# A change to a kernel

A Trainium2 kernel in Tile for eight cores. Each change is traced through the code before it is run; then its result is given, and at the end why.

## The inputs

The reference program's inputs, by name, type and shape, before any split over the cores:

~~~text
L0_attn_hidden_states: bfloat16 [4, 1024, 256]
L0_attn_queries: bfloat16 [4, 64, 256]
L0_attn_combiners: bfloat16 [4, 256, 64]
L0_ffn_W1: bfloat16 [8, 256, 1024]
L0_ffn_b1: bfloat16 [8, 1024]
L0_ffn_W2: bfloat16 [8, 1024, 256]
L0_ffn_b2: bfloat16 [8, 256]
L0_ffn_Wr: bfloat16 [256, 8]
L0_ffn_br: bfloat16 [8]
L0_c: bfloat16 [4, 256]
L0_wmod: bfloat16 [256, 1536]
L1_attn_w0: bfloat16 [256, 1024]
L1_attn_w1: bfloat16 [1024, 256]
L1_attn_w2: bfloat16 [256, 1024]
L1_ffn_router_w: bfloat16 [8, 256]
L1_ffn_expert_weights: bfloat16 [8, 256, 256]
L1_c: bfloat16 [4, 256]
L1_wmod: bfloat16 [256, 1536]
~~~

## The kernel

This version passes the check below. Parts that the changes do not touch are left out, as marked.

~~~python
import concourse.bass as bass
from concourse import mybir
from concourse.libnrt import get_dma_mask_from_physical, logical_to_physical_core_id
BF = mybir.dt.bfloat16
F32 = mybir.dt.float32
ALU = mybir.AluOpType
ACT = mybir.ActivationFunctionType
AX = mybir.AxisListType
GROUPS = [list(range(8))]
CAP = 56
def input_shard_spec():
    b = ("core_a", "core_b")
    return {
        "L0_attn_hidden_states": (b, None, None),
        "L0_c": (b, None),
        "L1_c": (b, None),
    }
def kernel(tc, ins, outs):
    nc = tc.nc
    with tc.sbuf_pool(name="flag", bufs=1) as fp:
        ok = fp.tile([128, 1], mybir.dt.int32, name="ok")
        with tc.sbuf_pool(name="cst", bufs=1) as cp, tc.sbuf_pool(name="wk", bufs=2) as wk, tc.psum_pool(
# ... lines 23 to 32 left out
def _emit(tc, nc, ins, outs, cp, wk, pp, ok):
    V, S, T, P, SY = nc.vector, nc.scalar, nc.tensor, nc.gpsimd, nc.sync
    def ct(shape, dt, name, tag=None):
        return cp.tile(shape, dt, name=name, tag=tag or name)
    def wt(shape, dt, name, bufs=2):
        return wk.tile(shape, dt, name=name, bufs=bufs)
    PS = {"w": 3, "y": 1, "acc": 2, "sm": 2}
    def ps(tag, shape, dt=F32):
        return pp.tile(shape, dt, name=f"ps_{tag}", tag=tag, bufs=PS[tag])
    def bc(ap, dims, shape):
        for d in dims:
            ap = ap.unsqueeze(d)
        return ap.to_broadcast(shape)
    x_in = ins["L0_attn_hidden_states"]
    pid = SY.partition_id()
    own = (pid % 2) * 512
    x_all = ct([128, 8, 256], BF, "x_all")
    SY.dma_start(x_all[:, 0:4, :], x_in[0, bass.ds(own, 512), :].rearrange("(n p) f -> p n f", p=128))
    SY.dma_start(x_all[:, 4:8, :], x_in[0, bass.ds(512 - own, 512), :].rearrange("(n p) f -> p n f", p=128))
    c_row = ct([4, 128], BF, "c_row")
    S.dma_start(c_row[0:2, :], ins["L0_c"][:, :].rearrange("o (k p) -> (o k) p", p=128))
# ... lines 54 to 62 left out
    SY.dma_start(wmod[0][:, :, 768:1536], wm0[:, :, 768:1536])
    wr0 = ct([128, 2, 8], BF, "wr0")
    SY.dma_start(wr0[:], ins["L0_ffn_Wr"][:, :].rearrange("(k p) e -> p k e", p=128))
    br0 = ct([1, 8], BF, "br0")
    SY.dma_start(br0[:], ins["L0_ffn_br"][:].rearrange("(o e) -> o e", o=1))
    b1r = ct([64, 128], BF, "b1r")
    SY.dma_start(b1r[:], ins["L0_ffn_b1"][:, :].rearrange("e (f p) -> (e f) p", p=128))
    b2 = ct([8, 256], BF, "b2")
    SY.dma_start(b2[:], ins["L0_ffn_b2"][:, :])
    rw1 = ct([8, 256], BF, "rw1")
    SY.dma_start(rw1[:], ins["L1_ffn_router_w"][:, :])
# ... lines 74 to 89 left out
    EW = ct([128, 2, 8, 256], BF, "EW")
    for k in range(2):
        SY.dma_start(EW[:, k], ins["L1_ffn_expert_weights"][:, k * 128 : (k + 1) * 128, :].rearrange("e p d -> p e d"))
    ones = ct([128, 128], BF, "ones")
    V.memset(ones[:], 1.0)
    scr = ct([128, 2], F32, "scr")
    S.activation(scr[:, 0:1], ones[:, 0:1], ACT.Silu)
    onesf = ct([128, 128], F32, "onesf")
    V.memset(onesf[:], 1.0)
    ident = ct([128, 128], BF, "ident")
    P.affine_select(out=ident[:], in_=ones[:], compare_op=ALU.is_equal, fill=0.0, base=0, pattern=[[-1, 128]], channel_multiplier=1)
    mhalf = ct([128, 4], F32, "mhalf")
    P.memset(mhalf[:], -0.5)
# ... lines 103 to 110 left out
    def late_consts():
        P.iota(iota_i[:], pattern=[[1, 64]], base=0, channel_multiplier=0)
        P.tensor_copy(iota8[:], iota_i[:, 0:8])
        P.tensor_scalar(iotas[:], iota_i[:], 1.0, None, op0=ALU.add)
        P.memset(iotas[:, CAP:64], -1.0)
        P.affine_select(out=triu[:], in_=ones[:], compare_op=ALU.is_ge, fill=0.0, base=0, pattern=[[1, 128]], channel_multiplier=-1)
    def later_consts():
        P.tensor_scalar(nident[:], ident[:], -1.0, None, op0=ALU.mult)
        P.memset(PT[:], 1.0)
        P.memset(sel[:], 1.0)
        P.affine_select(out=sel[:], in_=sel[:], compare_op=ALU.is_equal, fill=0.0, base=0, pattern=[[-1, 8], [0, 128]], channel_multiplier=1)
# ... lines 122 to 127 left out
    PT = ct([128, 8], F32, "PT")
# ... lines 129 to 136 left out
    cs = ct([128, 4], BF, "cs")
    col = [ct([128, 6, 2], F32, f"col{L}") for L in range(2)]
    gbc = [ct([128, 2, 256], F32, f"gbc{L}") for L in range(2)]
    QT = ct([128, 2, 256], BF, "QT")
    QD = ct([128, 2, 256], BF, "QD")
# ... lines 142 to 157 left out
    def mods_mm(L, v0, tag):
        pc = ps(tag, [128, 3, 2])
        for v_ in range(3):
            for ch in range(2):
                o = (v0 + v_) * 256 + ch * 128
                for k in range(2):
                    T.matmul(pc[:, v_, ch : ch + 1], wmod[L][:, k, o : o + 128], cs[:, 2 * L + k : 2 * L + k + 1], start=k == 0, stop=k == 1)
        return pc
    def mods_col(L, v0, pc):
        c = col[L]
        V.tensor_copy(c[:, v0 : v0 + 3, :], pc[:])
        V.tensor_scalar(c[:, v0 + 1, :], c[:, v0 + 1, :], 1.0, None, op0=ALU.add)
        g = c[:, v0 + 2, :]
        sg = wt([128, 2], F32, "sg")
        ab = wt([128, 2], F32, "ab")
        V.tensor_scalar(sg[:], g, 0.0, 2.0, op0=ALU.is_ge, op1=ALU.mult)
        V.scalar_tensor_tensor(ab[:], g, -1.0, g, op0=ALU.mult, op1=ALU.max)
        V.tensor_scalar(ab[:], ab[:], 0.25, None, op0=ALU.max)
        V.scalar_tensor_tensor(g, sg[:], -1.0, ab[:], op0=ALU.add, op1=ALU.mult)
    def gate_diag(L, v0):
        dg = wt([128, 2, 128], F32, "dg")
        for ch in range(2):
            P.tensor_scalar(dg[:, ch, :], ident[:], col[L][:, v0 + 2, ch : ch + 1], None, op0=ALU.mult)
        return dg
    def gate_bc(dg, lhs, dst, tag):
        pg = ps(tag, [128, 256])
        T.matmul(pg[:], lhs[:], dg[:].rearrange("p a b -> p (a b)"), start=True, stop=True)
        S.copy(dst, pg[:])
    def stats(i, src):
        V.bn_stats(st[:, i, :], src)
    def lnorm1(i, eng):
        dst, src = xn[:, i, :, 0:128], x_all[:, i, :].rearrange("p (c f) -> p c f", c=2)
        if eng == "s":
            S.activation(dst, src, ACT.Identity, bias=nma[:, i : i + 1], scale=ra[:, i : i + 1])
        else:
            V.tensor_scalar(dst, src, ra[:, i : i + 1], nma[:, i : i + 1], op0=ALU.mult, op1=ALU.add)
    pst = ps("sm", [128, 4], BF)
    T.transpose(pst[:], c_row[:], ident[0:4, 0:4])
    S.activation(cs[:], pst[:], ACT.Silu)
    for g in range(2):
        gs = slice(4 * g, 4 * g + 4)
        for i in range(4 * g, 4 * g + 4):
            V.bn_stats(st[:, i, :], x_all[:, i, :])
        for i in range(4 * g, 4 * g + 4):
            V.bn_aggr(mv[:, i, :], st[:, i, :])
        V.tensor_scalar(ve[:, gs], mv[:, gs, 1], 1e-5, None, op0=ALU.add)
        P.tensor_tensor(ra[:, gs], ve[:, gs], mhalf[:], op=ALU.pow)
    pc = mods_mm(0, 0, "y")
    pq = []
    for kc in range(2):
        p_ = ps("w", [128, 2, 128], BF)
        for ac in range(2):
            T.transpose(p_[:, ac, :], q_sb[:, ac, kc * 128 : (kc + 1) * 128], ident[:])
        S.copy(QT[:, kc, :], p_[:].rearrange("p a b -> p (a b)"))
    V.scalar_tensor_tensor(nma[:, 0:4], mv[:, 0:4, 0], -1.0, ra[:, 0:4], op0=ALU.mult, op1=ALU.mult)
    lnorm1(0, "v")
    lnorm1(1, "s")
    lnorm1(2, "v")
    mods_col(0, 0, pc)
    sa0, D0 = col[0][:, 0, :], col[0][:, 1, :]
    for kc in range(2):
        P.tensor_scalar(sab[:, kc, :], bdm[:], sa0[:, kc : kc + 1], None, op0=ALU.mult)
    for kc in range(2):
        P.tensor_scalar(Qs[:, kc, :], QT[:, kc, :], sa0[:, kc : kc + 1], None, op0=ALU.mult)
    late_consts()
    lnorm1(3, "s")
    V.scalar_tensor_tensor(nma[:, 4:8], mv[:, 4:8, 0], -1.0, ra[:, 4:8], op0=ALU.mult, op1=ALU.mult)
    lnorm1(4, "v")
    lnorm1(5, "v")
    lnorm1(6, "s")
    lnorm1(7, "v")
    for kc in range(2):
        V.tensor_scalar(cmD[:, kc, :], cmb[:, kc].rearrange("p a h -> p (a h)"), D0[:, kc : kc + 1], None, op0=ALU.mult)
    for ch in range(2):
        V.tensor_scalar(QD[:, ch, :], QT[:, ch, :], D0[:, ch : ch + 1], None, op0=ALU.mult)
    V.tensor_scalar(Ssa[:], sa0, 1024.0, None, op0=ALU.mult)
    gs = [ps("w", [128, 129]) for _ in range(2)]
    pts = [ps("acc", [128, 512], BF) for _ in range(2)]
    for i in (0, 2, 1, 3, 4, 5, 7, 6):
        for ch in range(2):
            T.matmul(gs[ch][:], xn[:, i, ch, 0:128], xn[:, i, ch, 0:129], start=i == 0, stop=i == 6)
            if i < 4:
                T.transpose(pts[ch][:, i * 128 : (i + 1) * 128], xn[:, i, ch, 0:128], ident[:])
    S.activation(hT[:, 1, :], pts[1][:], ACT.Identity, bias=sa0[:, 1:2], scale=D0[:, 1:2])
    for ch in range(2):
        S.copy(scol[:, ch : ch + 1], gs[ch][:, 128:129])
        V.tensor_tensor(Gb[:, ch, :], gs[ch][:, 0:128], bdm[:], op=ALU.mult)
        S.activation(sbd[:, ch, :], bdm[:], ACT.Copy, scale=scol[:, ch : ch + 1])
    for ch in range(2):
        V.scalar_tensor_tensor(v[:, ch : ch + 1], scol[:, ch : ch + 1], D0[:, ch : ch + 1], Ssa[:, ch : ch + 1], op0=ALU.mult, op1=ALU.add)
    pP1 = ps("w", [128, 2, 256])
    pP2 = ps("y", [128, 2, 256])
    pr1 = ps("sm", [128, 2, 256])
    for ch in range(2):
        T.matmul(pr1[:, ch, :], sab[:, ch, :], cmb[:, ch].rearrange("p a h -> p (a h)"), start=True, stop=True)
    for ch in range(2):
        T.matmul(pP1[:, ch, :], Gb[:, ch, :], cmD[:, ch, :], start=True, stop=True)
    for ch in range(2):
        T.matmul(pP2[:, ch, :], sbd[:, ch, :], cmD[:, ch, :], start=True, stop=True)
    pc = mods_mm(0, 3, "sm")
    S.copy(r1[:], pr1[:])
    dg = wt([128, 2, 128], F32, "dg")
    for ch in range(2):
        S.activation(dg[:, ch, :], ident[:], ACT.Copy, scale=col[0][:, 2, ch : ch + 1])
    V.tensor_copy(P1[:], pP1[:])
    for ch in range(2):
        V.tensor_scalar(Qv[:, ch, :], QT[:, ch, :], v[:, ch : ch + 1], None, op0=ALU.mult)
    gate_bc(dg, bdf, gm[:], "w")
    V.tensor_copy(P2[:], pP2[:])
    V.tensor_scalar(hT[:, 0, :], pts[0][:], D0[:, 0:1], sa0[:, 0:1], op0=ALU.mult, op1=ALU.add)
    sb0, Db0 = col[0][:, 3, :], col[0][:, 4, :]
    Wrm = ct([128, 2, 8], BF, "Wrm")
    sbb = ct([128, 2, 128], BF, "sbb")
    mods_col(0, 3, pc)
    dgb = gate_diag(0, 3)
    pas = [ps("acc", [128, 512]) for _ in range(2)]
    for h in range(2):
        T.matmul(pas[h][:], ident[:], x_all[:, 2 * h : 2 * h + 2, :].rearrange("p n f -> p (n f)"), start=True, stop=False, skip_group_check=True)
    pms = []
    for pr_ in range(2):
        pm = ps("w", [128, 128])
        pms.append(pm)
        sl = slice(pr_ * 128, (pr_ + 1) * 128)
        n = 0
        for l_, r_ in ((QD, P1), (Qs, P2), (Qv, r1)):
            for ch in range(2):
                T.matmul(pm[:], l_[:, ch, sl], r_[:, ch, sl], start=n == 0, stop=n == 5)
                n += 1
        V.tensor_tensor(Mb[:, pr_, :], pm[:], gm[:, sl], op=ALU.mult)
    for i in range(4):
        dst = pas[i // 2][:, (i % 2) * 256 : (i % 2) * 256 + 256]
        for ch in range(2):
            T.matmul(dst[:, ch * 128 : (ch + 1) * 128], hT[:, ch, i * 128 : (i + 1) * 128], Mb[:, ch, :], start=False, stop=True, skip_group_check=True)
    for k in range(2):
        V.tensor_scalar(sbb[:, k, :], ones[:], sb0[:, k : k + 1], None, op0=ALU.mult)
        V.tensor_scalar(Wrm[:, k, :], wr0[:, k, :], Db0[:, k : k + 1], None, op0=ALU.mult)
    def warm(n, tag):
        pd = ps(tag, [128, 512])
        for _ in range(n):
            T.matmul(pd[:], ident[:], x_warm, start=True, stop=True)
    x_warm = x_all[:, 0:2, :].rearrange("p n f -> p (n f)")
    def ln_stats(srcs, key):
        st_ = wt([128, 2, 6], F32, "st" + key)
        mv_ = wt([128, 2, 2], F32, "mv" + key)
        return st_, mv_
    def ln_rs(mv_, key):
        ve_ = wt([128, 2], F32, "ve" + key)
        V.tensor_scalar(ve_[:], mv_[:, :, 1], 1e-5, None, op0=ALU.add)
        r_ = wt([128, 2], F32, "r" + key)
        P.tensor_tensor(r_[:], ve_[:], mhalf[:, 0:2], op=ALU.pow)
        return r_
    def ln_apply(srcs, mv_, r_, xdst, key):
        nm = wt([128, 2], F32, "nm" + key)
        V.scalar_tensor_tensor(nm[:], mv_[:, :, 0], -1.0, r_[:], op0=ALU.mult, op1=ALU.mult)
        V.tensor_scalar(xdst[:, 0, :], srcs[0], r_[:, 0:1], nm[:, 0:1], op0=ALU.mult, op1=ALU.add)
        S.activation(xdst[:, 1, :], srcs[1], ACT.Identity, bias=nm[:, 1:2], scale=r_[:, 1:2])
    def ln_pre(srcs, key):
        st_, mv_ = ln_stats(srcs, key)
        for i in range(2):
            V.bn_stats(st_[:, i, :], srcs[i])
        for i in range(2):
            V.bn_aggr(mv_[:, i, :], st_[:, i, :])
        return mv_, ln_rs(mv_, key)
    def tr_half(xsrc):
        pts_ = []
        for ch in range(2):
            pt = ps("sm", [128, 256], BF)
            for t in range(2):
                T.transpose(pt[:, t * 128 : (t + 1) * 128], xsrc[:, t, ch * 128 : (ch + 1) * 128], ident[:])
            pts_.append(pt)
        return pts_
    def mod_half(pt, hT_, D, s):
        V.tensor_scalar(hT_[:, 0, :], pt[0][:], D[:, 0:1], s[:, 0:1], op0=ALU.mult, op1=ALU.add)
        S.activation(hT_[:, 1, :], pt[1][:], ACT.Identity, bias=s[:, 1:2], scale=D[:, 1:2])
    def top2(lg, name):
        mx = wt([128, 2, 8], F32, "mx" + name)
        ix = wt([128, 2, 8], mybir.dt.uint32, "ix" + name)
        for i in range(2):
            V.max(mx[:, i, :], lg[:, i, :])
        for i in range(2):
            V.max_index(ix[:, i, :], mx[:, i, :], lg[:, i, :])
        oh = wt([128, 2, 2, 8], F32, "oh" + name)
        V.tensor_tensor(oh[:], bc(iota8[:], [1, 1], [128, 2, 2, 8]), bc(ix[:, :, 0:2], [3], [128, 2, 2, 8]), op=ALU.is_equal)
        return mx, [oh[:, :, 0, :], oh[:, :, 1, :]]
    gb0 = gbc[0][:, 1, :]
    brb = ct([128, 8], F32, "brb")
    b1T = ct([128, 64], F32, "b1T")
    b2g = ct([8, 256], BF, "b2g")
    hidb = [ct([128, 8, 2, 64], BF, f"hid{i}") for i in range(3)]
    mxc = ct([128, 2], F32, "mxc")
    xh1 = [ct([128, 2, 256], BF, f"xn1_{h}") for h in range(2)]
    pass_src = [[pas[h][:, t * 256 : t * 256 + 256] for t in range(2)] for h in range(2)]
    moe_in = [None, None]
    pbr = ps("sm", [128, 8])
    for k in range(2):
        T.matmul(pbr[:], sbb[:, k, :], wr0[:, k, :], start=k == 0, stop=False)
    T.matmul(pbr[:], ones[0:1, :], br0[:], start=False, stop=True)
    pb1 = ps("sm", [128, 64], BF)
    T.transpose(pb1[:], b1r[:], ident[0:64, 0:64])
    pgb = ps("y", [128, 256])
    T.matmul(pgb[:], onesf[:], dgb[:].rearrange("p a b -> p (a b)"), start=True, stop=True)
    warm(6, "w")
    lna = [ln_pre(pass_src[0], "b"), None]
    S.copy(x1[:, 0:2, :].rearrange("p n f -> p (n f)"), pas[0][:])
    lna[1] = ln_pre(pass_src[1], "b")
    ln_apply([x1[:, 0, :], x1[:, 1, :]], *lna[0], xh1[0], "b")
    V.tensor_copy(brb[:], pbr[:])
    S.copy(gb0, pgb[:])
    for hb in hidb:
        P.memset(hb[:, :, :, CAP:64], 0.0)
    P.tensor_tensor(b2g[:], b2[:], gb0[0:8, :], op=ALU.mult)
    def prep0(h):
        xh = xh1[h]
        wtag = "sm" if h else "w"
        pt = tr_half(xh)
        xT = wt([128, 2, 256], BF, "xT", bufs=1)
        V.tensor_copy(xT[:, 0, :], pt[0][:])
        S.copy(xT[:, 1, :], pt[1][:])
        yield
        pl = ps("sm", [128, 2, 8])
        for t in range(2):
            for k in range(2):
                T.matmul(pl[:, t, :], xT[:, k, t * 128 : (t + 1) * 128], Wrm[:, k, :], start=k == 0, stop=k == 1)
        yield
        lg = wt([128, 2, 8], F32, "lg")
        V.tensor_tensor(lg[:], pl[:], bc(brb[:], [1], [128, 2, 8]), op=ALU.add)
        mx, oh = top2(lg, "0")
        mask = wt([128, 2, 8], BF, "mask")
        V.tensor_tensor(mask[:], oh[0], oh[1], op=ALU.add)
        if h:
            yield
        pcu = ps("sm", [128, 2, 8])
        T.matmul(pcu[:], triu[:], mask[:], start=True, stop=True)
        d = wt([128, 2], F32, "d")
        V.tensor_tensor(d[:], mx[:, :, 1], mx[:, :, 0], op=ALU.subtract)
        S.activation(d[:], d[:], ACT.Tanh, scale=0.5)
        yield
        cm = ct([128, 2, 8], F32, f"cm{h}")
        V.tensor_tensor(cm[:], pcu[:], mask[:], op=ALU.mult)
        Sm = ct([128, 8, 2, 64], BF, f"Sm{h}")
        for t in range(2):
            V.tensor_tensor(Sm[:, :, t, :], bc(iotas[:], [1], [128, 8, 64]), bc(cm[:, t, :], [2], [128, 8, 64]), op=ALU.is_equal)
            if h:
                yield
        xs = ct([128, 2, 8, 2, CAP], BF, f"xs{h}")
        for t in range(2):
            for ch in range(2):
                px = ps("y" if h == 0 and t == 1 and ch == 1 else wtag, [128, 8, CAP])
                T.matmul(px[:], xh[:, t, ch * 128 : (ch + 1) * 128], Sm[:, :, t, 0:CAP], start=True, stop=True)
                if ch == 0:
                    V.tensor_scalar(xs[:, ch, :, t, :], px[:], Db0[:, ch : ch + 1], sb0[:, ch : ch + 1], op0=ALU.mult, op1=ALU.add)
                else:
                    S.activation(xs[:, ch, :, t, :], px[:], ACT.Identity, bias=sb0[:, ch : ch + 1], scale=Db0[:, ch : ch + 1])
                if h:
                    yield
        moe_in[h] = [xs, None, None]
        if h == 0:
            yield
        w = wt([128, 2, 2], F32, "w12")
        V.tensor_scalar(w[:, :, 0], d[:], -0.5, 0.5, op0=ALU.mult, op1=ALU.add)
        V.tensor_scalar(w[:, :, 1], d[:], 0.5, 0.5, op0=ALU.mult, op1=ALU.add)
        ws = wt([128, 2, 8], F32, "ws")
        wst = wt([128, 2, 8], F32, "wst")
        V.tensor_tensor(ws[:], oh[0], w[:, :, 0:1].to_broadcast([128, 2, 8]), op=ALU.mult)
        V.tensor_tensor(wst[:], oh[1], w[:, :, 1:2].to_broadcast([128, 2, 8]), op=ALU.mult)
        wb = wt([128, 2, 8], BF, "wb")
        V.tensor_tensor(wb[:], ws[:], wst[:], op=ALU.add)
        yield
        Sw = wt([128, 8, 2, 64], BF, "Sw", bufs=1)
        for t in range(2):
            P.tensor_tensor(Sw[:, :, t, :], Sm[:, :, t, :], bc(wb[:, t, :], [2], [128, 8, 64]), op=ALU.mult)
        V.tensor_reduce(mxc[:, h : h + 1], cm[:], op=ALU.max, axis=AX.XY)
        yield
        pw = ps("sm", [8, 256], BF)
        for t in range(2):
            T.transpose(pw[:, t * 128 : (t + 1) * 128], wb[:, t, :], ident[:])
        wT = ct([8, 256], BF, f"wT{h}")
        V.tensor_copy(wT[:], pw[:])
        yield
        if h:
            yield
        pC = ps("sm", [128, 8, 128], BF)
        C = ct([128, 8, 128], BF, f"C{h}")
        for e in range(8):
            T.transpose(pC[:, e, :], Sw[:, e].rearrange("p t s -> p (t s)"), ident[:])
        S.copy(C[:], pC[:])
        moe_in[h] = [xs, C, wT]
    x2 = ct([128, 4, 256], F32, "x2")
    cnt = [0]
    def up(h, e):
# ... lines 448 to 450 left out
        for fg in range(2):
# ... lines 452 to 456 left out
            for f4 in range(4):
# ... lines 458 to 461 left out
                else:
                    V.tensor_scalar(hid[:, f, :, 0:CAP], pw[:, f4], bias, 0.0, op0=ALU.add, op1=ALU.max)
        return hid
    def down(h, e, hid):
        py = ps("y", [128, 256])
        for f in range(8):
            T.matmul(py[:], hid[:, f].rearrange("p t s -> p (t s)"), W2[e][:, f, :], start=f == 0, stop=f == 7)
        yb = wt([128, 256], BF, "yb", bufs=6)
        V.tensor_tensor(yb[:], py[:], gb0, op=ALU.mult)
        return yb
    accs = {}
    def comb(h, e, yb):
        xs, C, wT = moe_in[h]
        if e == 0:
            accs[h] = [ps("acc", [128, 256]) for _ in range(2)]
            for t in range(2):
                T.matmul(accs[h][t][:], wT[:, t * 128 : (t + 1) * 128], b2g[:], start=True, stop=False, skip_group_check=True)
        for t in range(2):
            sl = slice(t * 64, t * 64 + 64)
            T.matmul(accs[h][t][:], C[sl, e, :], yb[sl, :], start=False, stop=e == 7, skip_group_check=True)
        if e == 7:
            for t in range(2):
                V.tensor_tensor(x2[:, 2 * h + t, :], accs[h][t][:], x1[:, 2 * h + t, :], op=ALU.add)
    sa1, D1, sb1, Db1 = (col[1][:, q, :] for q in (0, 1, 3, 4))
    ga1, gb1 = gbc[1][:, 0, :], gbc[1][:, 1, :]
    aw1g = ct([128, 8, 256], BF, "aw1g", tag="x_all")
    rwT = ct([128, 2, 8], BF, "rwT")
    def setup1():
        pa_ = mods_mm(1, 0, "sm")
        pb_ = mods_mm(1, 3, "sm")
        yield
        mods_col(1, 0, pa_)
        mods_col(1, 3, pb_)
        d0 = gate_diag(1, 0)
        d1 = gate_diag(1, 3)
        yield
        yield
        yield
        gate_bc(d0, onesf, ga1, "sm")
        yield
        gate_bc(d1, onesf, gb1, "sm")
        yield
        prw = ps("sm", [128, 2, 8], BF)
        for k in range(2):
            T.transpose(prw[:, k, :], rw1[:, k * 128 : (k + 1) * 128], ident[0:8, 0:8])
        V.tensor_copy(rwT[:], prw[:])
    def pool_fold():
        for f in range(8):
            P.tensor_tensor(aw1g[:, f], aw1[:, f], ga1, op=ALU.mult)
            if f % 2:
                yield
        for e in range(8):
            for k in range(2):
                P.tensor_tensor(EW[:, k, e], EW[:, k, e], gb1, op=ALU.mult)
            yield
    h3T = [ct([128, 2, 256], BF, f"h3T{h}") for h in range(2)]
    xn2 = [ct([128, 2, 256], BF, f"xn2_{h}") for h in range(2)]
    def prep1(h):
        src = [x2[:, 2 * h, :], x2[:, 2 * h + 1, :]]
        l = ln_pre(src, "c")
        yield
        ln_apply(src, *l, xn2[h], "c")
        yield
        if h == 0:
            yield
        mod_half(tr_half(xn2[h]), h3T[h], D1, sa1)
    z0, z2 = [None, None], [None, None]
    la = ct([128, 4], F32, "la")
    def zphase(h):
        z0[h] = ct([128, 8, 256], BF, f"z0_{h}", tag=f"W2_{3 * h}")
        z2[h] = ct([128, 8, 256], BF, f"z2_{h}", tag=f"W2_{3 * h + 1}")
        hd = ct([128, 8, 256], BF, f"hd_{h}", tag=f"W2_{3 * h + 2}")
        for fg in range(4):
            p0, p2 = ps("w", [128, 2, 256]), ps("w" if fg % 2 else "y", [128, 2, 256])
            for pz_, w in ((p0, aw0), (p2, aw2)):
                for q in range(2):
                    f = 2 * fg + q
                    for k in range(2):
                        T.matmul(pz_[:, q, :], w[:, k, f * 128 : (f + 1) * 128], h3T[h][:, k, :], start=k == 0, stop=k == 1)
            fs = slice(2 * fg, 2 * fg + 2)
            s = wt([128, 2, 256], BF, "s", bufs=2)
            S.activation(s[:], p0[:], ACT.Silu)
            V.tensor_copy(z2[h][:, fs, :], p2[:])
            V.tensor_tensor(hd[:, fs, :], s[:], z2[h][:, fs, :], op=ALU.mult)
            S.copy(z0[h][:, fs, :], p0[:])
            yield
        po = ps("acc", [128, 2, 256])
        for ch in range(2):
            T.matmul(po[:, ch, :], nident[:], h3T[h][:, ch, :], start=True, stop=False, skip_group_check=True)
            for f in range(8):
                T.matmul(po[:, ch, :], aw1[:, f, ch * 128 : (ch + 1) * 128], hd[:, f, :], start=False, stop=f == 7, skip_group_check=True)
        for t in range(2):
            sq = wt([128, 2, 128], BF, "sq")
            S.activation(sq[:], po[:, :, t * 128 : (t + 1) * 128], ACT.Square, accum_out=la[:, 2 * h + t : 2 * h + t + 1])
    def run(g):
        for _ in g:
            pass
    g0 = prep0(0)
    next(g0)
    V.tensor_copy(b1T[:], pb1[:])
    S.copy(x1[:, 2:4, :].rearrange("p n f -> p (n f)"), pas[1][:])
    warm(1, "w")
    next(g0)
    warm(3, "w")
    next(g0)
    warm(2, "w")
    next(g0)
    ln_apply([x1[:, 2, :], x1[:, 3, :]], *lna[1], xh1[1], "b")
    warm(2, "w")
    later_consts()
    g1 = prep0(1)
    bg = [g0, g1, setup1()]
    def bgstep():
        while bg:
            try:
                next(bg[0])
                return
            except StopIteration:
                bg.pop(0)
    items = [(h, e) for h in range(2) for e in range(8)]
    hid = up(*items[0])
    next(g1)
    bgstep()
    pend = []
    def flush(keep):
        while len(pend) > keep:
            comb(*pend.pop(0))
    zg = [None, None]
    for n, (h, e) in enumerate(items):
        if n + 1 < 16:
            nxt = up(*items[n + 1])
        else:
            zg[0] = zphase(0)
            next(zg[0])
            nxt = None
        bgstep()
        yb = down(h, e, hid)
        bgstep()
        if e in (0, 4):
            flush(0)
            if e == 0 and h == 1:
                bg.append(prep1(0))
                bg.append(pool_fold())
        hid = nxt
        pend.append((h, e, yb))
    flush(0)
    while bg:
        bgstep()
    bg.append(prep1(1))
    bgstep()
    ev = ct([128, 8, 4], F32, "ev")
    rcv = [ct([128, 8, 256], BF, f"rcv{t}", tag=f"W1_{t}") for t in range(4)]
    with tc.collective(replica_groups=GROUPS, shared_outs=[ev[:]], sems=1) as cc:
        for _ in range(3):
# ... lines 616 to 620 left out
        for t in range(4):
            for q in range(2):
                P.memset(rcv[t][:, 4 * q : 4 * q + 4], 0.0)
        P.tensor_scalar(lossw[:], onesf[:], -0.001 / 131072.0, None, op0=ALU.mult)
        run(zphase(1))
        x_warm = aw1[:, 0:2, :].rearrange("p n f -> p (n f)")
        warm(6, "w")
        inc = cc.remote_dma_broadcast_einops(ev[:], la[:], remote_sem=cc.sems[0], repeat="R p f -> S p R f")
        cc.wait_inc(cc.sems[0], inc, acquire=[ev[:]])
    pl = ps("sm", [128, 32])
    T.matmul(pl[:], lossw[:], ev[:].rearrange("p r n -> p (r n)"), start=True, stop=True)
    warm(9, "w")
    ls = ct([128, 8], F32, "ls")
    V.tensor_reduce(ls[:], pl[:].rearrange("p (b c) -> p c b", b=4), op=ALU.add, axis=AX.X)
    dec = ct([128, 8], F32, "dec")
    V.tensor_scalar(dec[:], ls[:], 1.0, None, op0=ALU.add)
    V.tensor_tensor_scan(PT[:, 1:8], dec[:, 0:7], onesf[:, 0:7], 1.0, op0=ALU.mult, op1=ALU.mult)
    Po = ct([128, 4], F32, "Po")
    Po2 = ct([128, 4], F32, "Po2")
    x3 = ct([128, 4, 256], F32, "x3", tag="xn")
    h2s = {}
    def sweep_act(i):
        h, sl = i // 2, slice((i % 2) * 128, (i % 2) * 128 + 128)
        sh = ct([128, 2, 8, 128], BF, f"sh{i}", tag=f"W2_{(6, 7, 2, 5)[i]}")
        for q in range(2):
            fs = slice(4 * q, 4 * q + 4)
            S.activation(sh[:, 0, fs], z0[h][:, fs, sl], ACT.Silu, scale=PT[:, bass.ds(joff + i, 1)])
            V.tensor_tensor(sh[:, 1, fs], sh[:, 0, fs], z2[h][:, fs, sl], op=ALU.mult)
        h2s[i] = sh
    def sweep_mm(i):
        po = ps("w", [128, 256])
        for f in range(8):
            T.matmul(po[:], h2s[i][:, 1, f, :], aw1g[:, f, :], start=f == 0, stop=f == 7)
        V.scalar_tensor_tensor(x3[:, i, :], po[:], Po2[:, i : i + 1], x2[:, i, :], op0=ALU.mult, op1=ALU.add)
    ffn_in = [None, None]
    def prep2(h, mv_, r_):
# ... lines 657 to 662 left out
        yield
        pl = ps("w", [128, 2, 8])
        for t in range(2):
            for k in range(2):
                T.matmul(pl[:, t, :], h4T[:, k, t * 128 : (t + 1) * 128], rwT[:, k, :], start=k == 0, stop=k == 1)
        yield
        mx = wt([128, 2, 8], F32, "mx1")
        ix = wt([128, 2, 8], mybir.dt.uint32, "ix1")
        for i in range(2):
            V.max(mx[:, i, :], pl[:, i, :])
        el = wt([128, 2, 8], F32, "el")
        V.tensor_tensor(el[:], pl[:], mx[:, :, 0:1].to_broadcast([128, 2, 8]), op=ALU.subtract)
        S.activation(el[:], el[:], ACT.Exp)
        for i in range(2):
            V.max_index(ix[:, i, :], mx[:, i, :], pl[:, i, :])
        oh = wt([128, 2, 2, 8], F32, "oh1")
        V.tensor_tensor(oh[:], bc(iota8[:], [1, 1], [128, 2, 2, 8]), bc(ix[:, :, 0:2], [3], [128, 2, 2, 8]), op=ALU.is_equal)
        mask = wt([128, 2, 8], F32, "mask1")
        V.tensor_tensor(mask[:], oh[:, :, 0, :], oh[:, :, 1, :], op=ALU.add)
        yield
        es = wt([128, 2, 2], F32, "es")
# ... lines 684 to 697 left out
        wb = wt([128, 2, 8], BF, "wb1")
        V.tensor_tensor(wb[:], em[:], bc(dn[:], [2], [128, 2, 8]), op=ALU.mult)
        V.tensor_tensor(bt[:], bt[:], dn[:], op=ALU.mult)
        xb = wt([128, 2, 256], F32, "xb")
# ... lines 702 to 704 left out
        yield
        pw = ps("sm", [8, 256], BF)
        for t in range(2):
            T.transpose(pw[:, t * 128 : (t + 1) * 128], wb[:, t, :], ident[:])
        wT = wt([8, 256], BF, "wT1")
        V.tensor_copy(wT[:], pw[:])
# ... lines 711 to 713 left out
    def ffn_w(i):
# ... lines 715 to 718 left out
        for q in range(2):
            pb = ps("w", [128, 4, 128])
            for e4 in range(4):
                T.matmul(pb[:, e4, :], sel[:, q * 4 + e4, :], wT[:, ts], start=True, stop=True)
            S.copy(wbc[:, q * 4 : q * 4 + 4], pb[:])
        yield
        for q in range(2):
            es = slice(q * 4, q * 4 + 4)
            for k in range(2):
                V.tensor_tensor(xw[:, es, k, :], bc(h4T[:, k, ts], [1], [128, 4, 128]), wbc[:, es], op=ALU.mult)
        xws[i] = xw
        yield
    pfs = {}
    def ffn_mm(i):
        pf = ps("acc", [128, 256])
        for e in range(8):
            for k in range(2):
                T.matmul(pf[:], xws[i][:, e, k, :], EW[:, k, e, :], start=e == 0 and k == 0, stop=e == 7 and k == 1)
        pfs[i] = pf
    def ffn_o(i):
        ob = wt([128, 256], BF, "ob")
        V.tensor_tensor(ob[:], pfs[i][:], ffn_in[i // 2][2][:, i % 2, :], op=ALU.add)
        return ob
# ... lines 742 to 765 left out
    def check_prep():
        V.reciprocal(eps[:], Po2[:])
        V.tensor_scalar(eps[:], eps[:], -1.0, None, op0=ALU.add)
        for i in range(4):
            P.tensor_scalar(nidE[:, i, :], nident[:], eps[:, i : i + 1], None, op0=ALU.mult)
        V.tensor_scalar(ovf[:], mxc[:], CAP + 0.5, 1e9, op0=ALU.is_gt, op1=ALU.mult)
    chk = {}
    def check(i, ch):
        sl = slice((i % 2) * 128, (i % 2) * 128 + 128)
        if ch == 0:
            chk[i] = ps("acc" if i == 3 else "y", [128, 2, 128])
        po = chk[i]
        T.matmul(po[:, ch, :], nident[:], h3T[i // 2][:, ch, sl], start=True, stop=False, skip_group_check=True)
        T.matmul(po[:, ch, :], nidE[:, i, :], h3T[i // 2][:, ch, sl], start=False, stop=False, skip_group_check=True)
        for f in range(8):
            T.matmul(po[:, ch, :], aw1[:, f, ch * 128 : (ch + 1) * 128], h2s[i][:, 1, f, :], start=False, stop=f == 7, skip_group_check=True)
    def check_sq(i):
        sq = wt([128, 2, 128], BF, "sq")
        S.activation(sq[:], chk[i][:], ACT.Square, scale=Po2[:, i : i + 1], accum_out=la2[:, i : i + 1])
    def flag_send(cc):
        dl = ct([128, 6], F32, "dl")
        V.tensor_tensor(dl[:, 0:4], la2[:], la[:], op=ALU.subtract)
        V.scalar_tensor_tensor(dl[:, 0:4], dl[:, 0:4], -1.0, dl[:, 0:4], op0=ALU.mult, op1=ALU.max)
        V.tensor_copy(dl[:, 4:6], ovf[:])
        V.tensor_reduce(fs_[:], dl[:], op=ALU.add, axis=AX.X)
        cc.remote_dma_broadcast_einops(fev[:].unsqueeze(2), fs_[:], remote_sem=cc.sems[4], repeat="R p f -> S p R f")
    def flag_recv(cc):
        cc.wait_inc(cc.sems[4], 16, acquire=[fev[:]])
        pk = ps("sm", [128, 8])
        T.matmul(pk[:], onesf[:], fev[:], start=True, stop=True)
        tot = ct([128, 1], F32, "tot")
        V.tensor_reduce(tot[:], pk[:], op=ALU.add, axis=AX.X)
        V.tensor_scalar(ok[:], tot[:], 2000.0, None, op0=ALU.is_le)
    with tc.collective(replica_groups=GROUPS, shared_outs=[r_[:] for r_ in rcv] + [fev[:]], sems=5) as cc:
# ... lines 800 to 837 left out
        next(w[1])
        warm(3, "acc")
        next(w[0])
        next(g1)
# ... lines 842 to 863 left out
def _emit_general(tc, nc, ins, outs, cp, wk, pp):
    V, S, T, P, SY = nc.vector, nc.scalar, nc.tensor, nc.gpsimd, nc.sync
    def ct(shape, dt, name):
        return cp.tile(shape, dt, name=name)
    def psbig(name):
        return pp.tile([128, 512], F32, name=name, tag="big", bufs=4)
    def pssm(shape, dt, name):
        return pp.tile(shape, dt, name=name, tag="sm", bufs=2)
    def psacc(name):
        return pp.tile([128, 512], F32, name=name, tag="acc", bufs=2)
    x_in = ins["L0_attn_hidden_states"]
    pid = SY.partition_id()
    own = (pid % 2) * 512
    x_all = ct([128, 8, 256], BF, "x_all")
    SY.dma_start(x_all[:, 0:4, :], x_in[0, bass.ds(own, 512), :].rearrange("(n p) f -> p n f", p=128))
    SY.dma_start(x_all[:, 4:8, :], x_in[0, bass.ds(512 - own, 512), :].rearrange("(n p) f -> p n f", p=128))
    c_row = ct([4, 128], BF, "c_row")
    S.dma_start(c_row[0:2, :], ins["L0_c"][:, :].rearrange("o (k p) -> (o k) p", p=128))
# ... lines 882 to 890 left out
    P.dma_start(cmb[:, 1], ins["L0_attn_combiners"][:, 128:256, :].rearrange("a p h -> p a h"))
    wr0 = ct([128, 2, 8], BF, "wr0")
    P.dma_start(wr0[:], ins["L0_ffn_Wr"][:, :].rearrange("(k p) e -> p k e", p=128))
    br0 = ct([1, 8], BF, "br0")
    P.dma_start(br0[:], ins["L0_ffn_br"][:].rearrange("(o e) -> o e", o=1))
    b1r = ct([64, 128], BF, "b1r")
    P.dma_start(b1r[:], ins["L0_ffn_b1"][:, :].rearrange("e (f p) -> (e f) p", p=128))
    b2 = ct([8, 256], BF, "b2")
    P.dma_start(b2[:], ins["L0_ffn_b2"][:, :])
    rw1 = ct([8, 256], BF, "rw1")
    P.dma_start(rw1[:], ins["L1_ffn_router_w"][:, :])
    W1, W2 = [], []
    for e in range(8):
        w = wk.tile([128, 2, 1024], BF, name="W1", bufs=3)
        SY.dma_start(w[:], ins["L0_ffn_W1"][e, :, :].rearrange("(k p) h -> p k h", p=128))
        W1.append(w)
        w = wk.tile([128, 8, 256], BF, name="W2", bufs=3)
# ... lines 908 to 916 left out
    EW = ct([128, 2, 8, 256], BF, "EW")
    for k in range(2):
        SY.dma_start(EW[:, k], ins["L1_ffn_expert_weights"][:, k * 128 : (k + 1) * 128, :].rearrange("e p d -> p e d"))
    ones = ct([128, 128], BF, "ones")
    P.memset(ones[:], 1.0)
    ident = ct([128, 128], BF, "ident")
    P.affine_select(out=ident[:], in_=ones[:], compare_op=ALU.is_equal, fill=0.0, base=0, pattern=[[-1, 128]], channel_multiplier=1)
    bdm = ct([128, 128], BF, "bdm")
    P.memset(bdm[:], 0.0)
    P.memset(bdm[0:64, 0:64], 1.0)
    P.memset(bdm[64:128, 64:128], 1.0)
    onesf = ct([128, 128], F32, "onesf")
    P.memset(onesf[:], 1.0)
    iota_i = ct([128, 8], mybir.dt.int32, "iota_i")
    P.iota(iota_i[:], pattern=[[1, 8]], base=0, channel_multiplier=0)
# ... lines 932 to 935 left out
    ps = pssm([128, 4], BF, "cT")
    T.transpose(ps[:], c_row[:], ident[0:4, 0:4])
    cs = ct([128, 4], BF, "cs")
    S.activation(cs[:], ps[:], ACT.Silu)
    csb = ct([128, 4, 128], BF, "csb")
    for i in range(4):
        V.tensor_scalar(csb[:, i, :], ones[:], cs[:, i : i + 1], None, op0=ALU.mult)
    colv, gbc = [None, None], [None, None]
    def mods(L):
        pc = pssm([128, 4, 2], F32, f"pc{L}")
        for vi, v in enumerate((0, 1, 3, 4)):
            for ch in range(2):
                o = v * 256 + ch * 128
                for k in range(2):
                    T.matmul(pc[:, vi, ch : ch + 1], wmod[L][:, k, o : o + 128], cs[:, 2 * L + k : 2 * L + k + 1], start=k == 0, stop=k == 1)
        col = ct([128, 4, 2], F32, f"col{L}")
        V.tensor_copy(col[:], pc[:])
        for vi in (1, 3):
            V.tensor_scalar(col[:, vi, :], pc[:, vi, :], 1.0, None, op0=ALU.add)
        colv[L] = col
        pg = psbig(f"pg{L}")
        for gi, v in enumerate((2, 5)):
            for k in range(2):
                T.matmul(pg[:, gi * 256 : gi * 256 + 256], csb[:, 2 * L + k, :], wmod[L][:, k, v * 256 : v * 256 + 256], start=k == 0, stop=k == 1)
        sg = wk.tile([128, 512], F32, name="sg", bufs=1)
        ab = wk.tile([128, 512], F32, name="ab", bufs=1)
        g = ct([128, 2, 256], F32, f"gbc{L}")
        V.tensor_scalar(sg[:], pg[:], 0.0, 2.0, op0=ALU.is_ge, op1=ALU.mult)
        V.tensor_scalar(ab[:], pg[:], -1.0, None, op0=ALU.mult)
        V.tensor_tensor(ab[:], ab[:], pg[:], op=ALU.max)
        V.tensor_scalar(ab[:], ab[:], 0.25, None, op0=ALU.max)
        V.scalar_tensor_tensor(g[:].rearrange("p a f -> p (a f)"), sg[:], -1.0, ab[:], op0=ALU.add, op1=ALU.mult)
        gbc[L] = g
    mods(0)
    sa0, D0 = colv[0][:, 0, :], colv[0][:, 1, :]
    QT = ct([128, 2, 256], BF, "QT")
    for kc in range(2):
        pq = pssm([128, 2, 128], BF, "pq")
        for ac in range(2):
            T.transpose(pq[:, ac, :], q_sb[:, ac, kc * 128 : (kc + 1) * 128], ident[:])
        V.tensor_copy(QT[:, kc, :], pq[:].rearrange("p a b -> p (a b)"))
    pb1 = pssm([128, 64], BF, "pb1")
# ... lines 978 to 985 left out
    QD = ct([128, 2, 256], BF, "QD")
# ... lines 987 to 1002 left out
    def ln_stats(srcs, n, name):
        st = wk.tile([128, n, 6], F32, name=f"st{name}", bufs=1)
        mv = wk.tile([128, n, 2], F32, name=f"mv{name}", bufs=1)
        for i in range(n):
            V.bn_stats(st[:, i, :], srcs(i))
            V.bn_aggr(mv[:, i, :], st[:, i, :])
        r = wk.tile([128, n], F32, name=f"r{name}", bufs=1)
        S.activation(r[:], mv[:, :, 1], ACT.Sqrt, bias=epst[:])
        V.reciprocal(r[:], r[:])
        nm = wk.tile([128, n], F32, name=f"nm{name}", bufs=1)
        V.scalar_tensor_tensor(nm[:], mv[:, :, 0], -1.0, r[:], op0=ALU.mult, op1=ALU.mult)
        return r, nm
    def normalize(dst, src, r, nm, i, eng):
        if eng == "v":
            V.tensor_scalar(dst, src, r[:, i : i + 1], nm[:, i : i + 1], op0=ALU.mult, op1=ALU.add)
        else:
            S.activation(dst, src, ACT.Identity, bias=nm[:, i : i + 1], scale=r[:, i : i + 1])
    def transpose_mod(xn, hT, scol, bcol):
        for ch in range(2):
            pt = pp.tile([128, 512], BF, name="pt", tag="sm", bufs=2)
            for i in range(4):
                T.transpose(pt[:, i * 128 : (i + 1) * 128], xn[:, i, ch * 128 : (ch + 1) * 128], ident[:])
            if ch == 0:
                V.tensor_scalar(hT[:, ch, :], pt[:], scol[:, ch : ch + 1], bcol[:, ch : ch + 1], op0=ALU.mult, op1=ALU.add)
            else:
                S.activation(hT[:, ch, :], pt[:], ACT.Identity, bias=bcol[:, ch : ch + 1], scale=scol[:, ch : ch + 1])
# ... lines 1029 to 1079 left out
    sb0, Db0 = colv[0][:, 2, :], colv[0][:, 3, :]
# ... lines 1081 to 1086 left out
    def top2(hT_, wr_, brow, name):
        pl = pssm([128, 4, 8], F32, f"pl{name}")
        for i in range(4):
            for k in range(2):
                T.matmul(pl[:, i, :], hT_[:, k, i * 128 : (i + 1) * 128], wr_[:, k, :], start=k == 0, stop=k == 1 and brow is None)
            if brow is not None:
                T.matmul(pl[:, i, :], ones[0:1, :], brow[:], start=False, stop=True)
        lg = wk.tile([128, 4, 8], F32, name=f"lg{name}", bufs=1)
        V.tensor_copy(lg[:], pl[:])
        mx = wk.tile([128, 4, 8], F32, name=f"mx{name}", bufs=1)
        ix = wk.tile([128, 4, 8], mybir.dt.uint32, name=f"ix{name}", bufs=1)
        for i in range(4):
            V.max(mx[:, i, :], lg[:, i, :])
            V.max_index(ix[:, i, :], mx[:, i, :], lg[:, i, :])
        ixf = wk.tile([128, 4, 2], F32, name=f"ixf{name}", bufs=1)
        V.tensor_copy(ixf[:], ix[:, :, 0:2])
        oh = []
        for k in range(2):
            o = wk.tile([128, 4, 8], F32, name=f"oh{name}{k}", bufs=1)
            V.tensor_tensor(o[:], iota8[:].unsqueeze(1).to_broadcast([128, 4, 8]), ixf[:, :, k : k + 1].to_broadcast([128, 4, 8]), op=ALU.is_equal)
            oh.append(o)
        return lg, mx, oh
    lg, mx, oh = top2(h1T, wr0, br0, "r0")
    d = wk.tile([128, 4], F32, name="d0", bufs=1)
    V.tensor_tensor(d[:], mx[:, :, 1], mx[:, :, 0], op=ALU.subtract)
    th = wk.tile([128, 4], F32, name="th", bufs=1)
    S.activation(th[:], d[:], ACT.Tanh, scale=0.5)
    w12 = wk.tile([128, 2, 4], F32, name="w12", bufs=1)
# ... lines 1115 to 1117 left out
    wt = wk.tile([128, 4, 8], F32, name="wt", bufs=1)
# ... lines 1119 to 1133 left out
    for e in range(8):
        hid = wk.tile([128, 8, 512], BF, name="hid", bufs=2)
# ... lines 1136 to 1171 left out
    PT = ct([128, 8], F32, "PT")
# ... lines 1173 to 1179 left out
    def hidden():
        for i in range(4):
            sl = slice(i * 128, (i + 1) * 128)
            s2 = wk.tile([128, 8, 128], BF, name="s2", bufs=2)
            S.activation(s2[:], z0[:, :, sl], ACT.Silu, scale=Po[:, i : i + 1])
            V.tensor_tensor(hd[:, :, sl], s2[:], z2[:, :, sl], op=ALU.mult)
# ... lines 1186 to 1188 left out
    with tc.collective(replica_groups=GROUPS, shared_outs=[e_[:] for e_ in ev], sems=7) as cc:
        for n in range(7):
            hidden()
            for ch in range(2):
# ... lines 1193 to 1195 left out
                for i in range(4):
                    sl = slice(i * 128, (i + 1) * 128)
                    df = wk.tile([128, 128], F32, name="df")
                    V.scalar_tensor_tensor(df[:], po[:, sl], Po2[:, i : i + 1], h3T[:, ch, sl], op0=ALU.mult, op1=ALU.subtract)
                    sq = wk.tile([128, 128], F32, name="sq")
# ... lines 1201 to 1206 left out
            ls = wk.tile([128, 8], F32, name="ls", bufs=1)
            V.tensor_reduce(ls[:], pl[:].rearrange("p (b c) -> p c b", b=4), op=ALU.add, axis=AX.X)
            dec = wk.tile([128, 8], F32, name="dec", bufs=1)
# ... lines 1210 to 1215 left out
    for i in range(4):
# ... lines 1217 to 1220 left out
        t = wk.tile([128, 256], F32, name="t3")
# ... lines 1222 to 1229 left out
    lg, mx, oh = top2(h4T, rwT, None, "r1")
    el = wk.tile([128, 4, 8], F32, name="el", bufs=1)
    V.tensor_tensor(el[:], mx[:], mx[:, :, 0:1].to_broadcast([128, 4, 8]), op=ALU.subtract)
    S.activation(el[:], el[:], ACT.Exp)
    es = wk.tile([128, 4], F32, name="es", bufs=1)
    V.tensor_reduce(es[:], el[:], op=ALU.add, axis=AX.X)
    V.reciprocal(es[:], es[:])
    pk = wk.tile([128, 4, 2], F32, name="pk", bufs=1)
    V.tensor_tensor(pk[:], el[:, :, 0:2], es[:].unsqueeze(2).to_broadcast([128, 4, 2]), op=ALU.mult)
    dn = wk.tile([128, 4], F32, name="dn", bufs=1)
    V.scalar_tensor_tensor(dn[:], pk[:, :, 0], 1e-6, pk[:, :, 1], op0=ALU.add, op1=ALU.add)
    V.reciprocal(dn[:], dn[:])
    wk2 = wk.tile([128, 4, 2], F32, name="wk2", bufs=1)
    V.tensor_tensor(wk2[:], pk[:], dn[:].unsqueeze(2).to_broadcast([128, 4, 2]), op=ALU.mult)
    pw_ = wk.tile([128, 4, 2], F32, name="pw_", bufs=1)
    V.tensor_tensor(pw_[:], pk[:], wk2[:], op=ALU.mult)
    bt = wk.tile([128, 4], F32, name="bt", bufs=1)
    V.tensor_tensor(bt[:], pw_[:, :, 0], pw_[:, :, 1], op=ALU.add)
    ws1 = ct([128, 4, 8], F32, "ws1")
    wt = wk.tile([128, 4, 8], F32, name="wtb", bufs=1)
# ... lines 1250 to 1255 left out
    for i in range(4):
        acc = wk.tile([128, 256], F32, name="acc")
# ... lines 1258 to 1289 left out
~~~

## The check

Each version is built for the chip and then run in the instruction-level simulator with its race detector on. The run must end, and the outputs must be finite and agree with the reference within bounds. A version can fail by a data race, a semaphore race, a deadlock, NaN or inf, wrong values, a read of memory that it has not written, or a refusal by the build. The simulator fills memory that was never written with NaN and refuses most reads of bytes that still belong to an earlier tile. Tile gives a tile its slot at its first write; tiles of one tag take their slots in the order in which the code first writes them, while other ready work may be reordered; a deadlock over slots is found when the kernel is built.

## Change 1, to the kernel above

~~~diff
--- before.py
+++ after.py
@@ -262,17 +262,26 @@
     V.tensor_copy(P1[:], pP1[:])
     for ch in range(2):
         V.tensor_scalar(Qv[:, ch, :], QT[:, ch, :], v[:, ch : ch + 1], None, op0=ALU.mult)
+    S.copy(col[0][:, 3:6, :], pc[:])
     gate_bc(dg, bdf, gm[:], "w")
     V.tensor_copy(P2[:], pP2[:])
     V.tensor_scalar(hT[:, 0, :], pts[0][:], D0[:, 0:1], sa0[:, 0:1], op0=ALU.mult, op1=ALU.add)
     sb0, Db0 = col[0][:, 3, :], col[0][:, 4, :]
     Wrm = ct([128, 2, 8], BF, "Wrm")
-    sbb = ct([128, 2, 128], BF, "sbb")
-    mods_col(0, 3, pc)
+    sbT = ct([128, 2], BF, "sbT")
+    c0 = col[0]
+    ga_, gl, gh = (wt([128, 2], F32, f"gate{i}") for i in range(3))
+    P.tensor_scalar(gh[:], c0[:, 5, :], 0.25, None, op0=ALU.max)
+    P.tensor_scalar(gl[:], c0[:, 5, :], -0.25, None, op0=ALU.min)
+    P.tensor_scalar(ga_[:], c0[:, 5, :], 0.0, None, op0=ALU.is_ge)
+    P.tensor_tensor(gh[:], gh[:], gl[:], op=ALU.subtract)
+    P.tensor_tensor(gh[:], gh[:], ga_[:], op=ALU.mult)
+    P.tensor_tensor(c0[:, 5, :], gh[:], gl[:], op=ALU.add)
     dgb = gate_diag(0, 3)
-    pas = [ps("acc", [128, 512]) for _ in range(2)]
-    for h in range(2):
-        T.matmul(pas[h][:], ident[:], x_all[:, 2 * h : 2 * h + 2, :].rearrange("p n f -> p (n f)"), start=True, stop=False, skip_group_check=True)
+    P.tensor_scalar(c0[:, 4, :], c0[:, 4, :], 1.0, None, op0=ALU.add)
+    P.tensor_copy(sbT[:], sb0)
+    for k in range(2):
+        P.tensor_scalar(Wrm[:, k, :], wr0[:, k, :], Db0[:, k : k + 1], None, op0=ALU.mult)
     pms = []
     for pr_ in range(2):
         pm = ps("w", [128, 128])
@@ -284,13 +293,13 @@
                 T.matmul(pm[:], l_[:, ch, sl], r_[:, ch, sl], start=n == 0, stop=n == 5)
                 n += 1
         V.tensor_tensor(Mb[:, pr_, :], pm[:], gm[:, sl], op=ALU.mult)
+    pas = [ps("acc", [128, 512]) for _ in range(2)]
+    for h in range(2):
+        T.matmul(pas[h][:], ident[:], x_all[:, 2 * h : 2 * h + 2, :].rearrange("p n f -> p (n f)"), start=True, stop=False, skip_group_check=True)
     for i in range(4):
         dst = pas[i // 2][:, (i % 2) * 256 : (i % 2) * 256 + 256]
         for ch in range(2):
             T.matmul(dst[:, ch * 128 : (ch + 1) * 128], hT[:, ch, i * 128 : (i + 1) * 128], Mb[:, ch, :], start=False, stop=True, skip_group_check=True)
-    for k in range(2):
-        V.tensor_scalar(sbb[:, k, :], ones[:], sb0[:, k : k + 1], None, op0=ALU.mult)
-        V.tensor_scalar(Wrm[:, k, :], wr0[:, k, :], Db0[:, k : k + 1], None, op0=ALU.mult)
     def warm(n, tag):
         pd = ps(tag, [128, 512])
         for _ in range(n):
@@ -340,7 +349,7 @@
         V.tensor_tensor(oh[:], bc(iota8[:], [1, 1], [128, 2, 2, 8]), bc(ix[:, :, 0:2], [3], [128, 2, 2, 8]), op=ALU.is_equal)
         return mx, [oh[:, :, 0, :], oh[:, :, 1, :]]
     gb0 = gbc[0][:, 1, :]
-    brb = ct([128, 8], F32, "brb")
+    brb = ct([1, 8], F32, "brb")
     b1T = ct([128, 64], F32, "b1T")
     b2g = ct([8, 256], BF, "b2g")
     hidb = [ct([128, 8, 2, 64], BF, f"hid{i}") for i in range(3)]
@@ -348,11 +357,11 @@
     xh1 = [ct([128, 2, 256], BF, f"xn1_{h}") for h in range(2)]
     pass_src = [[pas[h][:, t * 256 : t * 256 + 256] for t in range(2)] for h in range(2)]
     moe_in = [None, None]
-    pbr = ps("sm", [128, 8])
+    pbr = ps("sm", [1, 8])
     for k in range(2):
-        T.matmul(pbr[:], sbb[:, k, :], wr0[:, k, :], start=k == 0, stop=False)
-    T.matmul(pbr[:], ones[0:1, :], br0[:], start=False, stop=True)
-    pb1 = ps("sm", [128, 64], BF)
+        T.matmul(pbr[:], sbT[:, k : k + 1], wr0[:, k, :], start=k == 0, stop=False)
+    T.matmul(pbr[:], ones[0:1, 0:1], br0[:], start=False, stop=True)
+    pb1 = ps("w", [128, 64], BF)
     T.transpose(pb1[:], b1r[:], ident[0:64, 0:64])
     pgb = ps("y", [128, 256])
     T.matmul(pgb[:], onesf[:], dgb[:].rearrange("p a b -> p (a b)"), start=True, stop=True)
@@ -360,12 +369,10 @@
     lna = [ln_pre(pass_src[0], "b"), None]
     S.copy(x1[:, 0:2, :].rearrange("p n f -> p (n f)"), pas[0][:])
     lna[1] = ln_pre(pass_src[1], "b")
+    V.tensor_copy(brb[:], pbr[:])
     ln_apply([x1[:, 0, :], x1[:, 1, :]], *lna[0], xh1[0], "b")
-    V.tensor_copy(brb[:], pbr[:])
-    S.copy(gb0, pgb[:])
     for hb in hidb:
         P.memset(hb[:, :, :, CAP:64], 0.0)
-    P.tensor_tensor(b2g[:], b2[:], gb0[0:8, :], op=ALU.mult)
     def prep0(h):
         xh = xh1[h]
         wtag = "sm" if h else "w"
@@ -376,12 +383,11 @@
         yield
         pl = ps("sm", [128, 2, 8])
         for t in range(2):
+            T.matmul(pl[:, t, :], onesf[0:1, :], brb[:], start=True, stop=False)
             for k in range(2):
-                T.matmul(pl[:, t, :], xT[:, k, t * 128 : (t + 1) * 128], Wrm[:, k, :], start=k == 0, stop=k == 1)
-        yield
-        lg = wt([128, 2, 8], F32, "lg")
-        V.tensor_tensor(lg[:], pl[:], bc(brb[:], [1], [128, 2, 8]), op=ALU.add)
-        mx, oh = top2(lg, "0")
+                T.matmul(pl[:, t, :], xT[:, k, t * 128 : (t + 1) * 128], Wrm[:, k, :], start=False, stop=k == 1)
+        yield
+        mx, oh = top2(pl, "0")
         mask = wt([128, 2, 8], BF, "mask")
         V.tensor_tensor(mask[:], oh[0], oh[1], op=ALU.add)
         if h:
@@ -559,15 +565,16 @@
     g0 = prep0(0)
     next(g0)
     V.tensor_copy(b1T[:], pb1[:])
+    S.copy(gb0, pgb[:])
     S.copy(x1[:, 2:4, :].rearrange("p n f -> p (n f)"), pas[1][:])
     warm(1, "w")
     next(g0)
-    warm(3, "w")
+    warm(4, "w")
     next(g0)
     warm(2, "w")
     next(g0)
     ln_apply([x1[:, 2, :], x1[:, 3, :]], *lna[1], xh1[1], "b")
-    warm(2, "w")
+    P.tensor_tensor(b2g[:], b2[:], gb0[0:8, :], op=ALU.mult)
     later_consts()
     g1 = prep0(1)
     bg = [g0, g1, setup1()]
~~~

### Trace

1. The diff, hunk by hunk.
 - Modulation: `S.copy(col[0][:, 3:6, :], pc[:])` replaces `mods_col(0, 3, pc)`. Six GpSimd operations build the gate in `gate0..2` and `c0[:, 5, :]`, and the +1 on row 4, `sbT` and `Wrm` also go to GpSimd. `pas` (tag "acc") moves below the `pms` loop, and `sbb` goes.
 - Bias: `brb` becomes [1, 8], `pbr` becomes [1, 8] on "sm", and `pb1` moves from "sm" to "w".
 - The `brb` copy moves up. The `gb0` copy and `b2g` move down.
 - `prep0`: a K=1 fp32 matmul puts the bias into `pl`, and `top2` reads `pl` from PSUM without `lg`.
 - Warm counts change: 3 to 4, and one `warm(2, "w")` is removed.

2. Does the new gate equal the old one? The old form is `(sg - 1) * ab`, with sg 2 or 0 and ab = max(|g|, 0.25).
 - The new form has gh = max(g, 0.25), gl = min(g, -0.25), ga = (g >= 0), and writes (gh - gl)*ga + gl.
 - For g = 0.1: gh 0.25, gl -0.25, ga 1, so 0.5 - 0.25 = 0.25. The old form gives 0.25.
 - For g = -0.6: gh 0.25, gl -0.6, ga 0, so -0.6, as the old form gives.
 - For g = 0.8: 1.05 - 0.25 = 0.8 within fp32 rounding. For g = 0 both give 0.25.
 The values agree.

3. Are the operands legal? `pc` lies in PSUM and its only new reader is `S.copy`, on ScalarE. The Trainium skill's PSUM page bars GpSimd from PSUM, and every `P.` line added here reads `c0`, `wr0`, the gate tiles, `sb0`, `b2` or `gb0`, all in SBUF. `gate0..2` are [128, 2] fp32 with two buffers, so growth is trivial, while `sbb` and `lg` go.

4. Are `Db0` and `sb0` used before they are final? `Db0 = col[0][:, 4, :]` is a view. The `S.copy` writes rows 3 to 5, `P.tensor_scalar(c0[:, 4, :], c0[:, 4, :], 1.0, ...)` adds one, and only then does `Wrm` read it. `sbT` reads row 3, which gets no +1, as before. `gate_diag(0, 3)` reads row 5 after the last gate write. Consecutive GpSimd instructions alone give no barrier between its cores, but each of these reads the partitions that the same core wrote, and Tile also tracks the dependencies. The `xs` lines read `Db0` and `sb0` much later. No stale read is found.

5. Can `pas` below `pms` jam "acc"? The order on the tag is pts[0], pts[1], pas[0], pas[1], with two slots.
 - The readers of `pts` are `S.activation(hT[:, 1, :], pts[1][:], ...)` and `V.tensor_scalar(hT[:, 0, :], pts[0][:], ...)`, both written earlier and dependent on no `pas`.
 - Each `pas` fills one bank of 512 fp32. Its start=True identity matmul still precedes the start=False matmuls into `dst`, so the bits are set over the whole bank first.
 - TensorE now does the six-matmul `pm` groups first; they need QD, P1, Qs, P2, Qv and r1, none of which depends on `pas`.
 No cycle arises.

6. Shapes of the bias. `sbT[:, k:k+1]` is K=128, M=1 and `wr0[:, k, :]` is K=128, N=8, giving [1, 8]. The third matmul is `ones[0:1, 0:1]` by `br0` [1, 8], also [1, 8]. Flags run start, none, stop. The old `sbb` was bf16 of sb0 in every column, so row 0 carries the same number that every partition had. `V.tensor_copy(brb[:], pbr[:])` reads exactly the one written partition.

7. Does the bias enter `pl` correctly? For t=0 the fp32 matmul `onesf[0:1, :]` by `brb[:]` has K=1, M=128, N=8 and start=True. Two bf16 matmuls with start=False then add, the last with stop.
 - For t=1 start=True clears the bank's bits, but not the finished data of t=0, by the skill's PSUM page; no later matmul adds to t=0.
 - Both operands within each matmul share a dtype, and PSUM is fp32 throughout. Would mixing fp32 and bf16 matmuls in one accumulation group matter? Accumulation happens on fp32 words in PSUM, so the numbers add up. The Trainium skill states no restriction on such a group, so a builder objection stays a small residue.
 - The sum equals the former `pl + brb`, apart from order of rounding.

8. May `top2` read PSUM? `V.max(mx[:, i, :], lg[:, i, :])` now has a PSUM input and an SBUF output. `V.max_index` has `mx` in SBUF and `pl` in PSUM: one PSUM tensor, inside the limit of one. `prep2` prints the same two instructions on its own PSUM `pl`. The maxima and the search read the same bits, so an index is found. `d` uses `mx` only, and no printed line in `prep0` still needs `lg`.

9. Slots of "sm" (two). The sequence is pr1, pc, pbr, two `pt`, pl, pcu.
 - pr1 ends at the r1 copy, pc at the `S.copy`, pbr at the `brb` copy, which comes before `prep0(0)` starts.
 - The two `pt` take both slots and end at the xT copies. pl takes one and is held until `max_index`, across one yield; pcu takes the other.
 - For h=1, between pl and its readers the loop emits printed work on "y" and "acc", and `bg` runs its generators in order, with setup1 after g1. The hidden lines of `up` are unchanged.
 No blocked chain appears.

10. Slots of "w" (three) and "y" (one). After `pms` come pb1, the warm(6) tile, then warm(1). pb1 ends at `V.tensor_copy(b1T[:], pb1[:])`, after the first `next(g0)`, which uses only "sm"; later "w" tiles have two other slots. On "y", pgb is freed by `S.copy(gb0, pgb[:])` after the same `next(g0)`. The next "y" tile is the px of t=1, ch=1 in the fourth `next(g0)`, written later. The copy needs only `pgb`, whose `dgb` comes from GpSimd work without a wait on "y".

11. Moved consumers of `gb0`: `b2g` is written after the `gb0` copy and before `items`; `comb` at e=0 reads it after that. `down` multiplies by `gb0` later too. The "dg" tag with two buffers sees dg, dgb, d0, d1 as before. Removing the warm matmuls takes no reader away, since `pd` is never read.

12. Weighing. No certain or schedule-dependent fault is found. The riskiest new access is the fp32 bias matmul opening the `pl` group, closed by its start=True on each t and the start=False that follows. The residue is a build check on the mixed group or on a GpSimd operation. The forecast is a pass.

Verdict before the run: it passes the check (chance of passing: 83 in 100).

### Result

The version passed the check.

## Why change 1 passed

A near version read memory that it had not written, or went out of bounds:

~~~text
concourse.bass_interp.WorkerFailure: Worker process crashed during simulation: 1 (exit code 1), 2 (exit code 1), 3 (exit code 1), 4 (exit code 1), 5 (exit code 1), 6 (exit code 1), 7 (exit code 1), 8 (exit code 1)
Worker 1 raised RuntimeError: Attempt to read data for sbuf tensor gbc0_216 (id: 62) accessed memory that's uninitialized
(The other workers' errors are in this exception's `raised`, and on stderr.)
~~~

From that version to this one:

~~~diff
--- before.py
+++ after.py
@@ -374,5 +374,4 @@
     for hb in hidb:
         P.memset(hb[:, :, :, CAP:64], 0.0)
-    P.tensor_tensor(b2g[:], b2[:], gb0[0:8, :], op=ALU.mult)
     def prep0(h):
         xh = xh1[h]
@@ -576,4 +575,5 @@
     next(g0)
     ln_apply([x1[:, 2, :], x1[:, 3, :]], *lna[1], xh1[1], "b")
+    P.tensor_tensor(b2g[:], b2[:], gb0[0:8, :], op=ALU.mult)
     later_consts()
     g1 = prep0(1)
~~~

The easiest place to break is the pair of moves around `gb0`. `S.copy(gb0, pgb[:])` leaves its place before `prep0` and goes behind the first `next(g0)`. Its reader `P.tensor_tensor(b2g[:], b2[:], gb0[0:8, :], op=ALU.mult)` therefore has to move later too. In this version it stands after the fourth `next(g0)`, past the copy, so Tile traces a read after the write and orders GpSimd behind ScalarE.

The near version left that line after the `hidb` memsets, ahead of the copy in the written order. Tile tracks a dependency from the accesses it has already traced, so the earlier read had no writer to wait for; the later copy could at most be held behind the read. The message names `gbc0_216` as uninitialized. `gb0` is `gbc[0][:, 1, :]`, and the b2g line is the only difference between the two versions, so the tie is firm.

The later readers keep the order as well: `yb` in `down` multiplies by `gb0`, and `comb` reads `b2g`, both from the `items` loop on.

The rule, write before read in traced order, comes from the code's order and the message. Elsewhere, `start=True` on each `onesf` matmul in `pl` clears the bits, and `pas` still opens with its identity matmul.

The trace in hindsight. The forecast was right. Step 11 decided it: "`b2g` is written after the `gb0` copy" is the order that the near version lacked. One statement is false on recount: step 9 puts work on "acc" between the `pl` of h=1 and its readers. In the printed loop that `pl` is written by the first `bgstep()` of n=1 and read in the second, and only `down(0, 1)`, with its `py` on "y", stands between them; no `comb` falls there, and the conclusion stands. Step 12 calls the `onesf` matmul "the riskiest new access", but the near run shows the `gb0` read was the one a small slip broke; step 11 had closed it. Step 9's list of "sm" tiles leaves out the earlier `pst`, which ends at the `cs` activation and changes no conclusion. Step 9 also leans on the partly left-out `up`. The pass settles step 7's doubt: neither the build nor the simulator objects to fp32 and bf16 matmuls in one group. Chip behaviour of that group is not run.

To carry over. When a tile's write is moved later in a Tile kernel, find every reader of it by name, views included, and check that each is still written after the new place of the write.
